# A change to a kernel

A Trainium2 kernel in raw Bass. Each change is traced through the code before it is run; then its result is given, and at the end why.

## The inputs

The reference program's inputs, by name, type and shape:

~~~text
L0_attn_x: float32 [4, 1024, 128]
L0_attn_ln_gamma: float32 [128]
L0_attn_ln_beta: float32 [128]
L0_attn_w_qkv: float32 [128, 384]
L0_attn_b_qkv: float32 [384]
L0_attn_w_out: float32 [128, 128]
L0_attn_b_out: float32 [128]
L0_ffn_W_fc: float32 [512, 128]
L0_ffn_W_proj: float32 [128, 512]
L1_attn_Wq: float32 [128, 128]
L1_attn_bq: float32 [128]
L1_attn_Wk: float32 [128, 128]
L1_attn_bk: float32 [128]
L1_attn_Wv: float32 [128, 128]
L1_attn_bv: float32 [128]
L1_attn_Wo: float32 [128, 128]
L1_attn_bo: float32 [128]
L1_ffn_cn_w1: float32 [128, 128]
L1_ffn_cn_b1: float32 [128]
L1_ffn_cn_w2: float32 [128, 64]
L1_ffn_cn_b2: float32 [64]
L1_ffn_cn_w3: float32 [64, 32]
L1_ffn_cn_b3: float32 [32]
L1_ffn_cn_w4: float32 [32, 1]
L1_ffn_cn_b4: float32 [1]
L1_ffn_gc_w1: float32 [128, 64]
L1_ffn_gc_b1: float32 [64]
L1_ffn_gc_w2: float32 [64, 32]
L1_ffn_gc_b2: float32 [32]
L1_ffn_gc_w3: float32 [32, 1]
L1_ffn_gc_b3: float32 [1]
L1_ffn_adaptive_range: float32 [1]
~~~

## The kernel

This version passes the check below. Parts that the changes do not touch are left out, as marked.

~~~python
from contextlib import ExitStack
import numpy as np
import concourse.bass as bass
from concourse import mybir
F32 = mybir.dt.float32
F32R = mybir.dt.float32r
BF16 = mybir.dt.bfloat16
I32 = mybir.dt.int32
ALU = mybir.AluOpType
ACT = mybir.ActivationFunctionType
AX = mybir.AxisListType
P = 128
B, T, C = 4, 1024, 128
# ... lines 14 to 16 left out
BT = T // P
HALF = 512
HT = HALF // P
G = 4
# ... lines 21 to 38 left out
H1, H2 = C // 2, C // 4
# ... lines 40 to 44 left out
COUPLING_LOADS = 23
# ... lines 46 to 69 left out
def by_columns(nc, out, weight, rows, start=True, stop=True):
    for c in range(0, P, COLUMN):
        ins = nc.tensor.matmul(out[c:c + COLUMN, :], weight[:, c:c + COLUMN], rows, start=start, stop=stop, tile_position=(0, c))
    return ins
class Chain:
    def __init__(self, eng, sem, base=0):
        self.eng, self.sem, self.base, self.n = eng, sem, base, 0
    def mark(self, ins):
        self.n += 1
        ins.then_inc(self.sem, 1)
    def wait(self):
        self.eng.wait_ge(self.sem, self.base + self.n)
    def after(self, ins):
        self.mark(ins)
        self.wait()
# ... lines 85 to 91 left out
RING = 4
# ... lines 93 to 108 left out
            "ident": sb("ident", [P, P]), "ident_bf": sb("ident_bf", [P, P], BF16),
            "mask_kq": sb("mask_kq", [P, P], BF16), "mask_qk": sb("mask_qk", [P, P], BF16),
            "x": sb("x", [P, NT, C]),
            "xn": sb("xn", [P, NT, C]),
# ... lines 113 to 116 left out
            "parts": [sb(f"parts{hf}", [P, 2, 2, HALF], F32R) for hf in range(2)],
# ... lines 118 to 173 left out
    for mask, sign in ((s["mask_kq"], 1), (s["mask_qk"], -1)):
# ... lines 175 to 177 left out
    for hf in range(2):
        tok = slice(T * (B - 1) + HALF * hf, T * (B - 1) + HALF * hf + HALF)
        for z, rows in enumerate((s["q_hl"][0], s["k_hl"][0])):
            sp.dma_start(rows[:, :, tok], s["parts"][hf][:, z, :, :].bitcast(F32)).then_inc(sems[hf], 16)
# ... lines 182 to 209 left out
        ins = pool.tensor_copy(s["vt"][b % 2][:, :, :, :, at:at + D].rearrange("p t g j d -> p (t g) j d"), by_head)
    return ins
def prologue(nc, a, s, x_t):
    M = 2 * B
    with ExitStack() as ctx:
        def sb(name, shape, dt=F32):
            return ctx.enter_context(nc.sbuf_tensor(f"p_{name}", shape, dt))
        def ps(name):
            return ctx.enter_context(nc.psum_tensor(f"p_{name}", [P, HALF], F32))
        sem = Semaphores(nc, s["ctx"], "p_")
# ... lines 220 to 231 left out
        parts, ext = s["early"] + s["parts"], s["ext"]
# ... lines 233 to 243 left out
        stored = [s[f"stored0{n}"] for n in range(4)]
        def h_t(m):
            return s["y"][:, HT * m:HT * m + HT, :].rearrange("p t c -> p (t c)")
        with nc.Block() as block:
            @block.sync
            def _(sp):
                for hf in range(2):
                    tiles = slice(HT * hf, HT * hf + HT)
# ... lines 252 to 316 left out
            def _(act):
# ... lines 318 to 337 left out
                for m in range(M):
# ... lines 339 to 341 left out
                    for z in range(2):
# ... lines 343 to 350 left out
                        nc.scalar.activation(square[hf][:, z, :], pq[hf][z][:, :], ACT.Square,
                                             bias=b_col[:, z:z + 1]).then_inc(squared, 1)
# ... lines 353 to 361 left out
            def _(dve):
# ... lines 363 to 444 left out
                for m in range(2, M):
# ... lines 446 to 450 left out
                    if m in (5, 6):
# ... lines 452 to 456 left out
                        for s2 in range(2):
                            dst, src, add = v_columns(misc, s["vt"][0], s["bv0"], hf, s2)
# ... lines 459 to 471 left out
            def _(pe):
# ... lines 473 to 480 left out
                        ins = nc.tensor.transpose(tr[m % 2][:, t * P:(t + 1) * P], hs[:, HT * m + t, :], s["ident"][:, :])
                    ins.then_inc(tr_ps, 1)
                def norms_of(m):
                    hf = m % 2
                    pe.wait_ge(squared, 2 * m + 2)
                    if m >= 2 and hf == 0:
                        pe.wait_ge(norm_in, m // 2)
                    for z in range(2):
                        at = 2 * KN * hf + KN * z
                        ins = nc.tensor.matmul(pn[at:at + KN, :], s["head_of"][:, :], square[hf][:, z, :],
                                               start=True, stop=True, tile_position=(0, at))
                    ins.then_inc(norm_ps, 1)
# ... lines 493 to 517 left out
                            ins = nc.tensor.transpose(misc[:, n * P:(n + 1) * P], fc[:, n, :], s["ident"][:, :])
# ... lines 519 to 521 left out
                            ins = nc.tensor.transpose(misc[:, n * P:(n + 1) * P], proj[:, n * P:(n + 1) * P], s["ident"][:, :])
# ... lines 523 to 531 left out
                nc.tensor.matmul(tr[0][0:1, 0:P], top[:, :], s["ident"][:, :], start=True, stop=True).then_inc(peak_turned, 1)
def first_row_maxima(nc, a, s):
    with ExitStack() as ctx:
        def sb(name, shape, dt=F32):
            return ctx.enter_context(nc.sbuf_tensor(f"m0_{name}", shape, dt))
        room = {
            "q_now": sb("q_now", [P, P], F32R)[:, :], "k_now": sb("k_now", [P, T], F32R)[:, :],
            "maxima": sb("maxima", [P, NT, H])[:, :, :], "base": sb("base", [P, BT, H])[:, :, :],
            "parts": sb("parts", [P, NT, P // H, H], BF16)[:, :, :, :], "rows": sb("rows", [3 * H, N])[:, :],
            "sc": [ctx.enter_context(nc.psum_tensor(f"m0_sc{n}", [P, T], F32))[:, :] for n in range(G)],
# ... lines 542 to 553 left out
def row_maxima(nc, a, s, layer, room):
    causal = layer == 1
    sem = Semaphores(nc, s["ctx"], f"m{layer}_")
    START = 1
    q_st, k_st = s["q_st"], s["k_st"]
    q_now, k_now, maxima, base, parts, rows, sc = (room[x] for x in ("q_now", "k_now", "maxima", "base", "parts", "rows", "sc"))
# ... lines 560 to 615 left out
    def dve_part(dve):
        if causal:
            dve.wait_ge(room["flagged"], room["flag_count"])
        with dve.If(dve.value_load(s["flag"][0:1, 0:1], min_val=0, max_val=1) > 0):
# ... lines 620 to 630 left out
            with dve.Fori(0, B) as b:
                for gp in range(2):
                    with dve.Fori(0, 2) as gs:
                        with dve.Fori(0, BT) as qt:
# ... lines 635 to 641 left out
                            for i in range(G):
                                source = sc[i]
                                if causal:
                                    source, done = masked, now * (2 * G - 1) + 2 * i + 1
# ... lines 646 to 660 left out
            for b in range(B):
                tiles = slice(b * BT, (b + 1) * BT)
# ... lines 663 to 678 left out
    work.update(stats=sb("stats", [P, HT, 6]), moments=sb("moments", [P, HT, 2]))
# ... lines 680 to 690 left out
        ins = nc.vector.tensor_scalar_add(work["var"][:, :], moments[:, :, 1], EPS)
    else:
        ins = root_step(nc, k - HT - 2, *(work[x][:, :] for x in ("var", "fix", "root", "rstd")))
# ... lines 694 to 696 left out
        ins = nc.vector.tensor_scalar(s["xs1"][:, HT * hf + n, :], s["x"][:, first + n, :], work["moments"][:, n, 0:1],
                                      work["rstd"][:, n:n + 1], ALU.subtract, ALU.mult)
    return ins
def side_fills():
    fills = []
    for b in range(B + 1):
        def fill(kind, batch, hf, *steps):
            fills.append((kind, batch, hf, [PER // 2 * b + at for at in steps]))
# ... lines 705 to 739 left out
def first_attention(nc, a, s, ctx, room):
    S = B * PER
# ... lines 742 to 758 left out
    sem = Semaphores(nc, s["ctx"], "a0_")
    q_st, k_st, vt, parts = s["q_st"], s["k_st"], s["vt"], s["parts"]
    probs = room["ring"]
    own, late = (t[:, :, :, :].bitcast(F32).rearrange("p z n t -> p (z n) t") for t in s["early"])
    hidden = [own[:, f, :] for f in range(FC)]
    on, xs1, norms = s["on"], s["xs1"], s["norms1"]
    turn = [late[:, n, :] for n in range(2)]
    recip = sb("recip", [P, HALF // 32, 2])
    mix = [late[:, 2 + hf, :].rearrange("p (t c) -> p t c", c=C) for hf in range(2)]
# ... lines 768 to 774 left out
    side_tiles = side[:, :].rearrange("p (t c) -> p t c", c=C)
# ... lines 776 to 778 left out
    side_ps, side_in, hid_rdy = sem("side_ps"), sem("side_in"), sem("hid_rdy")
    xs0_rdy, skip_rdy, spiked, th_rdy, gated = (sem(x) for x in ("xs0_rdy", "skip_rdy", "spiked", "th_rdy", "gated"))
    scaled, updated, ln1, xs1_rdy, scaled_w = (sem(x) for x in ("scaled", "updated", "ln1", "xs1_rdy", "scaled_w"))
    sq_rdy = sem("sq_rdy")
    stored = [s[f"stored1{hf}"] for hf in range(2)]
    def tiles(b, hf):
        return slice(BT * b + HT * hf, BT * b + HT * hf + HT)
# ... lines 786 to 804 left out
        for name, slots, wait in (("L0_attn_w_out", s["wo_x"], s["wo_in"]), ("L1_attn_Wo", s["wo_x1"], s["w1_in"])):
# ... lines 806 to 827 left out
    def act_part(act):
        for t in range(S):
            b, gp, qh, gs, kt = place(t)
            if t >= RING:
                act.wait_ge(pv_done, t - RING + 1)
            for pair in range(2):
                unit = 2 * t + pair
                act.wait_ge(scored, unit + 1)
                nc.scalar.activation(probs[t % RING][:, 2 * pair:2 * pair + 2, :], scores[unit % SLOTS][:, :, :],
                                     ACT.Exp).then_inc(expd, 1)
# ... lines 838 to 842 left out
    def pool_part(pool):
        def update(b, hf):
            pool.wait_ge(side_in, fill_index("mix", b, hf) + 1)
            pool.wait_ge(gated, 2 * b + hf + 1)
            pool.tensor_tensor(mix[hf][:, :, :], mix[hf][:, :, :], s["y"][:, tiles(b, hf), :], ALU.mult).then_inc(scaled, 1)
            pool.wait_ge(scaled, 2 * b + hf + 1)
            x = s["x"][:, tiles(b, hf), :]
            pool.tensor_tensor(x, x, mix[hf][:, :, :], ALU.add).then_inc(updated, 1)
        def skips(b):
            for hf in range(2):
                pool.wait_ge(xs0_rdy, 2 * b + hf + 1)
                skip = s["xn"][:, tiles(b, hf), :]
                pool.tensor_tensor(skip, skip, s["bo"][:, 0:1, :].broadcast_to([P, HT, C]), ALU.add).then_inc(skip_rdy, 1)
        def squares(b, hf):
            for f in range(FC):
                pool.wait_ge(side_in, fill_index("fc", b, (hf, f)) + 1)
                pool.tensor_tensor(hidden[f], hidden[f], hidden[f], ALU.mult).then_inc(hid_rdy, 1)
        def norm_squares(b, hf):
            for z in range(2):
                pool.wait_ge(side_in, fill_index("qk"[z], b, hf) + 1)
                if b > 0:
                    pool.wait_ge(side_in, fill_index("norm", b - 1, hf) + 1)
                high = parts[hf][:, z, 0, :].bitcast(F32)
                pool.tensor_tensor(square[hf][:, z, :], high, high, ALU.mult).then_inc(sq_rdy, 1)
# ... lines 867 to 880 left out
    def dve_part(dve):
# ... lines 882 to 913 left out
        def gate(b, hf):
            y = s["y"][:, tiles(b, hf), :]
            dve.wait_ge(th_rdy, 2 * b + hf + 1)
            nc.vector.scalar_tensor_tensor(y, th[hf][:, :, :], 1.0, y, ALU.add, ALU.mult).then_inc(gated, 1)
        def extra(b, r):
            if b == 0 and r == 9:
                dve.wait_ge(s["wo_in"], 16 * (G + 2))
                nc.vector.tensor_scalar_mul(s["wo_x"][:, :], s["wo_x"][:, :], GATE_SCALE)
                nc.vector.tensor_scalar_mul(s["bo"][:, 0, :], s["bo"][:, 0, :], GATE_SCALE).then_inc(scaled_w, 1)
            if b == 0 and r == 13:
                dve.wait_ge(s["w1_in"], 16 * (G + 6))
                nc.vector.tensor_scalar_mul(s["wo_x1"][:, :], s["wo_x1"][:, :], 0.5)
# ... lines 926 to 933 stand in the diff
                        ins = nc.vector.tensor_scalar(s["xn"][:, n, :], s["x"][:, n, :], s["mean"][:, n:n + 1],
                                                      s["skip_r"][:, n:n + 1], ALU.subtract, ALU.mult)
                    if r % 2 == 0:
# ... lines 937 to 943 left out
            for hf, at, own in ((1, 6, b - 1), (0, 29, b)):
                if 0 <= own < B and not (own == B - 1 and hf == 1):
# ... lines 946 to 951 left out
                    if r == at + 2:
                        norm1.wait()
                        normed_half(nc, s, work, first, hf).then_inc(xs1_rdy, 1)
        def evacuate(n, kind, b, hf):
            dve.wait_ge(side_ps, n + 1)
# ... lines 957 to 964 left out
            elif kind == "v0":
                if b >= 2:
                    dve.wait_ge(pv_done, PER * (b - 1))
                for s2 in range(2):
                    dst, src, add = v_columns(side, vt[b % 2], s["bv0"], hf, s2)
# ... lines 970 to 974 left out
                ins = nc.vector.tensor_tensor(mix[hf][:, :, :], side_tiles, s["xn"][:, tiles(b, hf), :], ALU.add)
# ... lines 976 to 981 left out
            elif kind in ("q", "k"):
                z = "qk".index(kind)
                bias = s["b_col1"][:, z:z + 1]
                high, low = parts[hf][:, z, 0, :], parts[hf][:, z, 1, :]
                if b == 0:
                    dve.wait_ge(s[f"stored0{2 + hf}"], 64)
                else:
                    dve.wait_ge(stored[hf], 32 * b)
# ... lines 990 to 993 left out
                ins = nc.vector.tensor_tensor(s["xn"][:, tiles(b, hf), :], side_tiles, s["bv1"][:, :, :], ALU.add)
# ... lines 995 to 1005 left out
    def pe_part(pe):
# ... lines 1007 to 1035 left out
        def piece_of(n, kind, b, hf, piece, pieces):
# ... lines 1037 to 1052 left out
            elif kind == "xt":
                pe.wait_ge(xs1_rdy, 2 * b + hf + 1)
                for t in range(HT):
                    ins = nc.tensor.transpose(side_tiles[:, t, :], xs1[:, HT * hf + t, :], s["ident"][:, :])
# ... lines 1057 to 1067 left out
            if piece == pieces - 1:
                ins.then_inc(side_ps, 1)
# ... lines 1070 to 1082 left out
def load_coupling_weights(sp, a, s):
# ... lines 1084 to 1092 left out
    for hf in range(2):
        wide, narrow = slice(H1 * hf, H1 * hf + H1), slice(H2 * hf, H2 * hf + H2)
        loads += [(cn["w3"][wide, narrow], a["L1_ffn_cn_w3"]), (cn["b2"][wide, :], column("L1_ffn_cn_b2"))]
    for q in range(P // H2):
        rows = slice(H2 * q, H2 * q + H2)
        loads += [(cn["w4"][rows, :], a["L1_ffn_cn_w4"]), (cn["b3"][rows, :], column("L1_ffn_cn_b3"))]
    assert len(loads) == COUPLING_LOADS
    for dst, src in loads:
        sp.dma_start(dst, src).then_inc(s["cn_in"], 16)
STREAMS = 2
# ... lines 1103 to 1111 stand in the diff
        return ctx.enter_context(nc.sbuf_tensor(f"n_{name}", shape, dt))
    sem = Semaphores(nc, s["ctx"], "n_")
    ROUNDS = STREAMS * CYCLES
    OWN = B - 1
    Q = P // 4
    w1, w2, w3, w4, b1, b2, b3, g1, g2, g3, gb1, gb2, scalars = (s["cn"][name] for name in (
        "w1", "w2", "w3", "w4", "b1", "b2", "b3", "g1", "g2", "g3", "gb1", "gb2", "scalars"))
    parts, on, xs1, norms = s["parts"], s["on"], s["xs1"], s["norms1"]
    w4_all, g3_all = sb("w4_all", [P, P]), sb("g3_all", [H2, P])
    half_b, sign, ranged = sb("half_b", [P, 2]), sb("sign", [P, 1]), sb("ranged", [P, 1])
    slope, lift, floor = sb("slope", [P, 1]), sb("lift", [P, 1]), sb("floor", [P, 1])
    above, inverse = sb("above", [P, 2]), sb("inverse", [P, 1])
    warm = sb("warm", [P, 2])
    mean = sb("mean", [P, B])
    u1, u2 = sb("gu1", [H1, B]), sb("gu2", [H2, B])
    gf, offset = sb("gf", [P, B]), sb("offset", [P, B])
    ring = room["ring"]
    h1 = [ring[0][:, 2 * k:2 * k + 2, :] for k in range(2)]
    h2, h3 = ring[1][:, 0:2, :], ring[1][:, 2, :]
# ... lines 1131 to 1137 stand in the diff
    top, peak = sb("top", [2 * KN, 1]), sb("peak", [1, 2 * KN])
    ps = pa, pb = room["ps"]
    layered, squashed = (sem.many(x, STREAMS) for x in ("layered", "squashed"))
    twisted = room["twisted"]
# ... lines 1142 to 1148 stand in the diff
    xt = s["y"][:, :, :].rearrange("p t c -> p (t c)")
    def state(b):
        return xt[:, T * b:T * b + T]
    def half(b, hf):
        return xt[:, T * b + HALF * hf:T * b + HALF * hf + HALF]
    def tiles(hf):
        return slice(BT * OWN + HT * hf, BT * OWN + HT * hf + HT)
    def by_tile(bank):
        return bank.rearrange("p (t c) -> p t c", c=C)
# ... lines 1158 to 1163 left out
    def ps_count(name):
        return SIDE_PS.index(name) + 1
    def act_count(name):
        return SIDE_ACT.index(name) + 1
    def dve_count(name):
        return SIDE_DVE.index(name) + 1
    attended = room["attended"]
    room["drained"] = (squashed[(ROUNDS - 1) % 2], squash_count(ROUNDS - 1, "t1"))
    def sp_part(sp):
# ... lines 1173 to 1177 left out
            sp.dma_start(s["q_st"][own, :, :].bitcast(F32), s["one_ext"].rearrange("(g j) t -> j g t", g=NG)).then_inc(ext_in, 16)
        for hf in range(2):
            sp.wait_ge(stored[hf], 32 * (B - 1))
        for gp in range(2):
# ... lines 1182 to 1191 stand in the diff
        sp.wait_ge(ext_in, 16 * 6)
    def pool_part(pool):
        def squares(hf):
            for z in range(2):
                pool.wait_ge(side_act, act_count(f"{'qk'[z]}3{hf}"))
                high = parts[hf][:, z, 0, :].bitcast(F32)
                pool.tensor_tensor(square[hf][:, z, :], high, high, ALU.mult).then_inc(sq_rdy, 1)
# ... lines 1199 to 1206 stand in the diff
    def act_part(act):
        def gelu(n, name, out, source, bias):
            z = n % 2
            nc.scalar.activation(out, source, ACT.Gelu, bias=bias[:, 0:1]).then_inc(squashed[z], 1)
        def first_layer(n, k):
            act.wait_ge(layered[n % 2], layer_count(n, f"w1b{k}"))
            gelu(n, f"g1b{k}", h1[k][:, :, :], ps[n % 2][:, 2 * k:2 * k + 2, :], b1)
        def second_layer(n):
            act.wait_ge(layered[n % 2], layer_count(n, "w2b1"))
            gelu(n, "g2", h2[:, :, :], ps[n % 2][:, 0:2, :], b2)
# ... lines 1217 to 1219 left out
        def couple(n, k):
            z = n % 2
            t = th[z][k][:, :, :]
            if k == 0:
                act.wait_ge(layered[z], layer_count(n, "w4"))
                if n < 2:
                    act.wait_ge(const, 2)
            nc.scalar.activation(t, ps[z][:, 2 * k:2 * k + 2, :], ACT.Tanh, bias=half_b[:, 0:1],
# ... lines 1228 to 1248 stand in the diff
            if k < 2:
                u, gb = ((u1, gb1), (u2, gb2))[k]
                nc.scalar.activation(u[:, cols], bank[0:u.shape[0], 0:2], ACT.Gelu, bias=gb[:, 0:1]).then_inc(gact, 1)
                return
            act.wait_ge(const, 2)
            nc.scalar.activation(gf[:, cols], bank[:, 0:2], ACT.Tanh, bias=half_b[:, 1:2], scale=0.5).then_inc(gact, 1)
            act.wait_ge(gact, 3 * z + 3)
            nc.scalar.activation(offset[:, cols], gf[:, cols], ACT.Identity, bias=floor[:, 0:1],
                                 scale=lift[:, 0:1]).then_inc(offs, 1)
        act.wait_ge(s["cn_in"], 16 * COUPLING_LOADS)
# ... lines 1259 to 1279 stand in the diff
            if n == 1:
# ... lines 1281 to 1304 stand in the diff
        def sums(hf):
            dve.wait_ge(side_act, act_count(f"xt3{hf}"))
            ch.mark(nc.vector.reduce_sum(s["xn_sums"][:, 2 * OWN + hf:2 * OWN + hf + 1], half(OWN, hf), axis=AX.X))
        def means(z):
            cols = slice(2 * z, 2 * z + 2)
            ch.after(nc.vector.reduce_sum(mean[:, cols], s["xn_sums"][:, 4 * z:4 * z + 4].rearrange("p (b t) -> p b t", b=2),
                                          axis=AX.X))
            nc.vector.tensor_scalar_mul(mean[:, cols], mean[:, cols], 1.0 / T).then_inc(mean_rdy, 1)
        def twist(n, k):
            z = n % 2
            out, t = state(2 * z + k), th[z][k][:, :, :].rearrange("p h t -> p (h t)")
            moved = change[k].rearrange("p h t -> p (h t)")
            if n < 2 and k == 0:
# ... lines 1318 to 1324 stand in the diff
                                                     out[src, :], ALU.add, ALU.mult)
            links.after(ins)
# ... lines 1327 to 1349 stand in the diff
        ins = nc.vector.tensor_tensor(mix[:, :, :], by_tile(pb[:, 1, :]), s["xn"][:, tiles(1), :], ALU.add)
        ins.then_inc(side_dve, 1)
        dve.wait_ge(side_dve, dve_count("mix31"))
        norm.after(nc.vector.tensor_tensor(mix[:, :, :], mix[:, :, :], s["y"][:, tiles(1), :], ALU.mult))
        norm.after(nc.vector.tensor_tensor(s["x"][:, tiles(1), :], s["x"][:, tiles(1), :], mix[:, :, :], ALU.add))
        for k in range(HALF_NORM_OPS):
# ... lines 1356 to 1366 stand in the diff
        twist(0, 0)
        flagged = Chain(dve, peaks)
# ... lines 1369 to 1375 stand in the diff
                dve.wait_ge(side_dve, dve_count("n31"))
                flagged.mark(nc.vector.reduce_max(top[:, :], norms[:, :], axis=AX.X))
        dve.wait_ge(peak_turned, 1)
        flagged.after(nc.vector.tensor_copy(peak[:, :], pb[0:1, 3, 0:2 * KN]))
        flagged.after(nc.vector.tensor_tensor(peak[:, 0:H], peak[:, 0:H], peak[:, KN:KN + H], ALU.mult))
        flagged.after(nc.vector.reduce_max(peak[:, H:H + 1], peak[:, 0:H], axis=AX.X))
# ... lines 1382 to 1385 left out
        dve.wait_ge(*room["drained"])
        nc.vector.memset(room["o_ps"], 0.0).then_inc(room["o_clear"], 1)
        twist(ROUNDS - 1, 1)
    def pe_part(pe):
        def first_layer(n, k):
            z = n % 2
            if n >= 2:
                pe.wait_ge(twisted[z], batch_count(n - 2, k))
            for hf in range(2):
                ins = nc.tensor.matmul(ps[z][:, 2 * k + hf, :], w1[:, :], half(2 * z + k, hf), start=True, stop=True)
            ins.then_inc(layered[z], 1)
        def second_layer(n, k):
            z = n % 2
            pe.wait_ge(squashed[z], squash_count(n, f"g1b{k}"))
            for hf in range(2):
                ins = nc.tensor.matmul(ps[z][H1 * hf:H1 * hf + H1, k, :], w2[:, :], h1[k][:, hf, :],
                                       start=True, stop=True, tile_position=(0, H1 * hf))
            ins.then_inc(layered[z], 1)
# ... lines 1404 to 1410 left out
        def last_layer(n):
            z = n % 2
            pe.wait_ge(squashed[z], squash_count(n, "g3"))
            if n == 0:
                pe.wait_ge(const, 2)
            if n == 1:
                pe.wait_ge(gact, 6)
# ... lines 1418 to 1422 left out
        def global_layer(z, k, bank):
            cols = slice(2 * z, 2 * z + 2)
            if k == 0:
                pe.wait_ge(mean_rdy, z + 1)
            else:
                pe.wait_ge(gact, 3 * z + k)
            if k == 2:
# ... lines 1430 to 1448 stand in the diff
                ins = nc.tensor.matmul(bank[KN * z:KN * z + KN, :], s["head_of"][:, :], square[hf][:, z, :],
                                       start=True, stop=True, tile_position=(0, KN * z))
            ins.then_inc(side_ps, 1)
        pe.wait_ge(s["cn_in"], 16 * COUPLING_LOADS)
        pe.wait_ge(*attended["side_in"])
        pe.wait_ge(*attended["slots"][1])
# ... lines 1455 to 1489 stand in the diff
                    pe.wait_ge(side_dve, dve_count("n31"))
                last_layer(n - 1)
            if n == 1:
                pe.wait_ge(side_dve, dve_count("n30"))
            first_layer(n, 1)
            second_layer(n, 0)
            second_layer(n, 1)
# ... lines 1497 to 1504 stand in the diff
                pe.wait_ge(peaks, 1)
                nc.tensor.matmul(pb[0:1, 3, 0:2 * KN], top[:, :], s["ident"][0:2 * KN, 0:2 * KN], start=True,
                                 stop=True).then_inc(peak_turned, 1)
            third_layer(n)
            if n == 1:
                global_layer(1, 1, pb[:, 3, :])
                global_layer(1, 2, pb[:, 3, :])
        pe.wait_ge(peaks, 2)
# ... lines 1513 to 1519 left out
def causal_steps():
    steps = []
    for gp in range(2):
        for qh in range(2):
# ... lines 1524 to 1531 left out
            for n, (pieces, masked) in enumerate(blocks):
                steps.append((gp, qh, pieces, masked, n == 0, n == len(blocks) - 1))
    return steps
def second_fills(per):
    fills = []
    for b in range(B + 1):
# ... lines 1538 to 1543 stand in the diff
        if b < B:
            fill("z", b, 0, 6)
            fill("z", b, 1, 7)
            fill("mix", b, 0, 15)
    return fills
def second_attention(nc, a, s, out_t, ctx, room):
    plan = causal_steps()
    PER1 = len(plan)
    S = B * PER1
# ... lines 1553 to 1568 left out
    sem = Semaphores(nc, s["ctx"], "a1_")
    q_st, k_st, vt, on = s["q_st"], s["k_st"], s["vt"], s["on"]
    probs = room["ring"]
    turn = [s["ext"][0][:, HALF * n:HALF * n + HALF] for n in range(2)]
# ... lines 1573 to 1579 stand in the diff
    staged = s["staged"][1]
    scored, expd, pv_done, masked = sem("scored"), sem("expd"), sem("pv_done"), sem("masked")
    o_clear, o_free, end_link, on_rdy = room["o_clear"], sem("o_free"), sem("end_link"), sem("on_rdy")
    side_ps, side_in, th_rdy, gated = sem("side_ps"), sem("side_in"), sem("th_rdy"), sem("gated")
# ... lines 1584 to 1586 left out
    kept = sem.many("kept", 2)
    def tiles(b, hf):
        return slice(BT * b + HT * hf, BT * b + HT * hf + HT)
# ... lines 1590 to 1592 left out
    def sp_part(sp):
# ... lines 1594 to 1597 left out
        def keep(b, hf):
            sp.wait_ge(updated, 2 * b + hf + 1)
            sp.dma_start(out_t[:, tiles(b, hf), :], s["x"][:, tiles(b, hf), :]).then_inc(kept[hf], 16)
        for hf in range(2):
# ... lines 1602 to 1610 left out
        for k in range(2):
            sp.wait_ge(tailed[k], 1)
            sp.dma_start(out_t[:, tail_tiles(k), :], s["x"][:, tail_tiles(k), :]).then_inc(kept[k], 16)
        sp.wait_ge(kept[0], 16 * (B + 1))
        sp.wait_ge(kept[1], 16 * B)
    def act_part(act):
        for t in range(S):
            b, r = divmod(t, PER1)
            if t == 2:
                act.wait_ge(twisted[0], 2 * CYCLES)
            if t >= RING:
                act.wait_ge(pv_done, t - RING + 1)
            for pair in range(2):
                unit = 2 * t + pair
                act.wait_ge(scored, unit + 1)
                nc.scalar.activation(probs[t % RING][:, 2 * pair:2 * pair + 2, :],
                                     scores[unit % SLOTS][:, :, :], ACT.Exp).then_inc(expd, 1)
            for hf in range(2):
                if r == TANH_AT[hf]:
# ... lines 1630 to 1632 left out
                    nc.scalar.activation(th[hf][:, :, :], s["y"][:, tiles(b, hf), :], ACT.Tanh, scale=0.5).then_inc(th_rdy, 1)
    def pool_part(pool):
        def update(b, hf):
            pool.wait_ge(side_in, fill_index("mix", b, hf) + 1)
            pool.wait_ge(gated, 2 * b + hf + 1)
            pool.tensor_tensor(mix[hf][:, :, :], mix[hf][:, :, :], s["y"][:, tiles(b, hf), :], ALU.mult).then_inc(scaled, 1)
            pool.wait_ge(scaled, 2 * b + hf + 1)
            x = s["x"][:, tiles(b, hf), :]
            pool.tensor_tensor(x, x, mix[hf][:, :, :], ALU.add).then_inc(updated, 1)
# ... lines 1642 to 1651 left out
        for t in range(S):
# ... lines 1653 to 1661 left out
            if b == B - 1 and r == 24:
                pool.wait_ge(gated, 2 * B)
                pool.tensor_tensor(mix[1][:, :, :], s["y"][:, tiles(b, 1), :], s["bo"][:, 1:2, :].broadcast_to([P, HT, C]),
                                   ALU.mult).then_inc(lifted, 1)
                pool.wait_ge(lifted, 1)
                x = s["x"][:, tiles(b, 1), :]
                pool.tensor_tensor(x, x, mix[1][:, :, :], ALU.add).then_inc(lifted, 1)
# ... lines 1669 to 1672 left out
        pool.tensor_tensor(x, x, mix[1][:, 0:2, :], ALU.add).then_inc(tailed[0], 1)
    def dve_part(dve):
        ends = Chain(dve, end_link)
        def lift(e):
# ... lines 1677 to 1691 left out
        def evacuate(n, kind, b, hf):
            dve.wait_ge(side_ps, n + 1)
            if kind == "v":
                nc.vector.tensor_tensor(s["xn"][:, tiles(b, hf), :], side_tiles, s["bv1"][:, :, :], ALU.add).then_inc(side_in, 1)
            elif kind == "z":
                nc.vector.tensor_copy(s["y"][:, tiles(b, hf), :], side_tiles).then_inc(side_in, 1)
            elif kind == "mix":
                if b > 0:
                    dve.wait_ge(updated, 2 * (b - 1) + hf + 1)
                nc.vector.tensor_tensor(mix[hf][:, :, :], side_tiles, s["bo"][:, 1:2, :].broadcast_to([P, HT, C]),
                                        ALU.add).then_inc(side_in, 1)
# ... lines 1703 to 1711 left out
        def gain(k):
# ... lines 1713 to 1716 left out
            nc.vector.tensor_tensor(mix[1][:, 2 * k:2 * k + 2, :], banks, s["y"][:, tail_tiles(k), :], ALU.mult).then_inc(gained, 1)
# ... lines 1718 to 1739 left out
        nc.vector.tensor_tensor(x, x, mix[1][:, 2:4, :], ALU.add).then_inc(tailed[1], 1)
    def pe_part(pe):
        def score(t):
# ... lines 1743 to 1748 left out
            for unit in (2 * t, 2 * t + 1):
                if unit >= SLOTS:
                    pe.wait_ge(expd, unit - SLOTS + 1)
                elif unit == SLOTS - 1:
                    pe.wait_ge(*room["freed"][0])
# ... lines 1754 to 1802 left out
        def piece_of(n, kind, b, hf, piece, pieces):
            if piece == 0:
                pe.wait_ge(side_in, n)
            if kind == "z":
                pe.wait_ge(twisted[b // 2], 2 * (CYCLES - 1) + b % 2 + 1)
                for t in range(HT):
                    ins = nc.tensor.transpose(side_tiles[:, t, :], s["y"][:, BT * b + HT * hf + t, :], s["ident"][:, :])
# ... lines 1810 to 1816 stand in the diff
                    ins = by_columns(nc, side_tiles[:, t, :], on[hf][:, t * P:(t + 1) * P], s["wo_x1"][:, :])
            if piece == pieces - 1:
                ins.then_inc(side_ps, 1)
        for pair in range(LAST):
# ... lines 1821 to 1837 left out
def attentions(nc, a, s, out_t):
    with ExitStack() as ctx:
        def sb(name, shape, dt=F32):
            return ctx.enter_context(nc.sbuf_tensor(f"c_{name}", shape, dt))
        sem = Semaphores(nc, s["ctx"], "c_")
        ring = sb("ring", [P, RING * G, HALF])
        flat = ring[:, :, :].rearrange("p n t -> p (n t)")
# ... lines 1845 to 1851 stand in the diff
        }
        at = N + NT * P // 2
        room.update({
            "rows": flat[0:3 * H, 0:N], "allowed": flat[:, at:at + 2 * T - P],
            "parts": flat[:, N:at].bitcast(BF16).rearrange("p (n r h) -> p n r h", r=P // H, h=H),
            "q_now": sb("q_now", [P, P], F32R)[:, :], "k_now": s["parts"][0][:, 0, :, :].rearrange("p n t -> p (n t)"), "masked": s["ext"][1][:, :],
# ... lines 1858 to 1917 left out
    for name, value in [(n, inputs[n]) for n in _INS] + list(position_rows().items()):
# ... lines 1919 to 1925 left out
~~~

## The check

Each version is built for the chip and then run in the instruction-level simulator with its race detector on. The run must end, and the outputs must be finite and agree with the reference within bounds. A version can fail by a data race, a semaphore race, a deadlock, NaN or inf, wrong values, a read of memory that it has not written, or a refusal by the build. The simulator fills memory that was never written with NaN and refuses most reads of bytes that still belong to an earlier tile.

## Change 1, to the kernel above

~~~diff
--- before.py
+++ after.py
@@ -926,8 +926,10 @@
                 nc.vector.tensor_scalar_mul(s["bo"][:, 1, :], s["bo"][:, 1, :], 0.5)
                 nc.vector.tensor_scalar_mul(s["w1"][:, 0, :], s["w1"][:, 0, :], SCALE)
                 nc.vector.tensor_scalar_mul(s["b_col1"][:, 0:1], s["b_col1"][:, 0:1], SCALE).then_inc(scaled_w, 1)
-            if b > 0 and r == 1:
+            if b > 0 and r == (0 if b == B else 1):
                 gate(b - 1, 1)
+            if b == 1 and r == 3:
+                room["constants"](dve)
             if b < B:
                 if 1 <= r <= HT:
                     for n in (BT * b + 2 * r - 2, BT * b + 2 * r - 1):
@@ -1103,9 +1105,9 @@
 TINY = 1.0e-12
 LAYERS = ("w1b0", "w1b1", "w2b0", "w2b1", "w3", "w4")
 SQUASHES = ("g1b0", "g1b1", "g2", "g3", "t0", "t1")
-SIDE_PS = ("xt30", "mix31", "q30", "k30", "xt31", "v30", "n30", "q31", "k31", "n31")
-SIDE_ACT = ("xt30", "q30", "k30", "xt31", "raw_q31", "q31", "raw_k31", "k31")
-SIDE_DVE = ("mix31", "q30", "k30", "v30", "n30", "n31")
+SIDE_PS = ("xt30", "mix31", "q30", "k30", "xt31", "n30", "q31", "k31", "n31")
+SIDE_ACT = ("xt30", "raw_q30", "q30", "raw_k30", "k30", "xt31", "raw_q31", "q31", "raw_k31", "k31")
+SIDE_DVE = ("mix31", "n30", "n31")
 FLAG_OPS = 5
 def middle(nc, a, s, ctx, room):
     def sb(name, shape, dt=F32):
@@ -1131,7 +1133,7 @@
     th = [[ring[2][:, 2 * k:2 * k + 2, :] for k in range(2)], room["th1"]]
     change = [s["early"][0][:, k, :, :].bitcast(F32) for k in range(2)]
     late = s["early"][1][:, :, :, :].bitcast(F32).rearrange("p z n t -> p (z n) t")
-    mix, xt31 = late[:, 0, :].rearrange("p (t c) -> p t c", c=C), room["xt31"]
+    mix, kept = late[:, 0, :].rearrange("p (t c) -> p t c", c=C), room["kept"]
     raw = [late[:, 2 + z, :] for z in range(2)]
     square = [s["ext"][0][:, HALF * hf:HALF * hf + HALF].bitcast(BF16).rearrange("p (z t) -> p z t", z=2) for hf in range(2)]
     work = half_norm_tiles(sb)
@@ -1142,7 +1144,7 @@
     side_ps, side_act, side_dve = sem("side_ps"), sem("side_act"), sem("side_dve")
     const, mean_rdy, gps, gact, offs = (sem(x) for x in ("const", "mean_rdy", "gps", "gact", "offs"))
     chain, twist_link, norm1 = sem("chain"), sem("twist_link"), sem("norm1")
-    peaks, low_rdy = room["flagged"], sem("low_rdy")
+    peaks, low_rdy, const_link = room["flagged"], sem("low_rdy"), sem("const_link")
     xs1_rdy, saved, sq_rdy, peak_turned = (sem(x) for x in ("xs1_rdy", "saved", "sq_rdy", "peak_turned"))
     ext_in = sem("ext_in")
     stored = [s[f"stored1{hf}"] for hf in range(2)]
@@ -1182,10 +1184,7 @@
             load_pair(sp, s, 1, 0, gp, s["staged"][1][gp])
         for hf in range(2):
             for z in range(2):
-                if hf == 0:
-                    sp.wait_ge(side_dve, dve_count(f"{'qk'[z]}30"))
-                else:
-                    sp.wait_ge(low_rdy, z + 1)
+                sp.wait_ge(low_rdy, 2 * hf + z + 1)
                 rows = (s["q_hl"][1], s["k_hl"][1])[z]
                 tok = slice(T * OWN + HALF * hf, T * OWN + HALF * hf + HALF)
                 sp.dma_start(rows[:, :, tok], parts[hf][:, z, :, :].bitcast(F32)).then_inc(stored[hf], 16)
@@ -1199,8 +1198,10 @@
         pool.wait_ge(*attended["pv_done"])
         pool.wait_ge(*attended["side_in"])
         squares(0)
+        pool.wait_ge(xs1_rdy, 1)
+        pool.tensor_copy(kept[0], half(OWN, 0)).then_inc(saved, 1)
         pool.wait_ge(side_act, act_count("xt31"))
-        pool.tensor_copy(xt31, half(OWN, 1)).then_inc(saved, 1)
+        pool.tensor_copy(kept[1], half(OWN, 1)).then_inc(saved, 1)
         for b in range(2):
             spread(pool, s, b)
         squares(1)
@@ -1228,21 +1229,16 @@
                                  scale=0.5).then_inc(squashed[z], 1)
         def turned_in(hf):
             act.wait_ge(side_ps, ps_count(f"xt3{hf}"))
-            nc.scalar.copy(half(OWN, hf), pb[:, 0, :]).then_inc(side_act, 1)
-        def high(z, hf, bank):
+            nc.scalar.copy(half(OWN, hf), pb[:, (0, 3)[hf], :]).then_inc(side_act, 1)
+        def copy_and_high(z, hf, bank):
             act.wait_ge(side_ps, ps_count(f"{'qk'[z]}3{hf}"))
             if z == 0:
                 act.wait_ge(stored[hf], 32 * OWN)
-            nc.scalar.activation(parts[hf][:, z, 0, :], bank, ACT.Identity,
-                                 bias=s["b_col1"][:, z:z + 1]).then_inc(side_act, 1)
-        def copy_and_high(z):
-            bank = ps[z][:, 3, :]
-            act.wait_ge(side_ps, ps_count(f"{'qk'[z]}31"))
-            if z == 0:
-                act.wait_ge(stored[1], 32 * OWN)
+            if hf == 1:
+                act.wait_ge(low_rdy, z + 1)
             bias = s["b_col1"][:, z:z + 1]
             nc.scalar.activation(raw[z], bank, ACT.Identity, bias=bias).then_inc(side_act, 1)
-            nc.scalar.activation(parts[1][:, z, 0, :], bank, ACT.Identity, bias=bias).then_inc(side_act, 1)
+            nc.scalar.activation(parts[hf][:, z, 0, :], bank, ACT.Identity, bias=bias).then_inc(side_act, 1)
         def global_layer(z, k, bank):
             cols = slice(2 * z, 2 * z + 2)
             act.wait_ge(gps, 3 * z + k + 1)
@@ -1259,21 +1255,23 @@
         nc.scalar.activation(warm[:, :], scalars[:, 0:2], ACT.Gelu)
         first_layer(0, 0)
         turned_in(0)
-        global_layer(0, 0, pb[:, 1, :])
         first_layer(0, 1)
-        high(0, 0, pb[:, 2, :])
-        global_layer(0, 1, pb[:, 1, :])
+        copy_and_high(0, 0, pb[:, 2, :])
         second_layer(0)
-        high(1, 0, pb[:, 3, :])
+        global_layer(0, 0, pa[:, 3, :])
+        copy_and_high(1, 0, pb[:, 3, :])
         for n in range(1, ROUNDS):
             third_layer(n - 1)
             if n == 1:
-                global_layer(0, 2, pb[:, 1, :])
-                turned_in(1)
+                global_layer(0, 1, pa[:, 3, :])
             if n == 2:
                 global_layer(1, 2, pb[:, 3, :])
             first_layer(n, 0)
+            if n == 1:
+                global_layer(0, 2, pa[:, 3, :])
             couple(n - 1, 0)
+            if n == 1:
+                turned_in(1)
             couple(n - 1, 1)
             first_layer(n, 1)
             second_layer(n)
@@ -1281,24 +1279,37 @@
                 global_layer(1, 0, pb[:, 3, :])
                 global_layer(1, 1, pb[:, 3, :])
             if n in (2, 3):
-                copy_and_high(n - 2)
+                copy_and_high(n - 2, 1, ps[n % 2][:, 3, :])
         third_layer(ROUNDS - 1)
+        nc.scalar.activation(warm[:, :], half_b[:, :], ACT.Exp)
         couple(ROUNDS - 1, 0)
         couple(ROUNDS - 1, 1)
-        nc.scalar.activation(warm[:, :], half_b[:, :], ACT.Exp)
+    def constants(dve):
+        ch = Chain(dve, const_link)
+        dve.wait_ge(s["cn_in"], 16 * COUPLING_LOADS)
+        nc.vector.tensor_copy(g3_all[:, :], g3[:, :].broadcast_to([H2, P])).then_inc(const, 1)
+        for q, value in enumerate((1.0, -1.0, -1.0, 1.0)):
+            ch.mark(nc.vector.memset(sign[Q * q:Q * q + Q, :], value))
+        ch.after(nc.vector.tensor_scalar_mul(ranged[:, :], scalars[:, 2:3], 0.3))
+        ch.mark(nc.vector.tensor_scalar(above[:, 0:1], ranged[:, :], TINY, None, ALU.max))
+        ch.mark(nc.vector.tensor_scalar(above[:, 1:2], ranged[:, :], -TINY, None, ALU.min))
+        ch.after(nc.vector.tensor_scalar(ranged[:, :], ranged[:, :], 0.0, None, ALU.is_ge))
+        ch.after(nc.vector.tensor_tensor(above[:, 0:1], above[:, 0:1], above[:, 1:2], ALU.subtract))
+        ch.after(nc.vector.scalar_tensor_tensor(ranged[:, :], above[:, 0:1], ranged[:, :], above[:, 1:2], ALU.mult, ALU.add))
+        ch.after(nc.vector.reciprocal(inverse[:, :], ranged[:, :]))
+        ch.mark(nc.vector.tensor_tensor(slope[:, :], ranged[:, :], sign[:, :], ALU.mult))
+        ch.mark(nc.vector.tensor_scalar_mul(floor[:, :], inverse[:, :], 0.1))
+        ch.after(nc.vector.tensor_tensor(lift[:, :], inverse[:, :], scalars[:, 2:3], ALU.mult))
+        nc.vector.tensor_scalar_mul(lift[:, :], lift[:, :], 0.7)
+        nc.vector.tensor_copy(w4_all[:, :], w4[:, :].broadcast_to([P, P]))
+        nc.vector.tensor_scalar_mul(half_b[:, :], scalars[:, 0:2], 0.5).then_inc(const, 1)
+    room["constants"] = constants
     def dve_part(dve):
         ch, links, norm = Chain(dve, chain), Chain(dve, twist_link), Chain(dve, norm1)
-        def low(z, hf, bank):
+        def low(z, hf):
             dve.wait_ge(side_act, act_count(f"{'qk'[z]}3{hf}"))
-            nc.vector.scalar_tensor_tensor(parts[hf][:, z, 1, :], bank, s["b_col1"][:, z:z + 1],
-                                           parts[hf][:, z, 0, :].bitcast(F32), ALU.add, ALU.subtract).then_inc(side_dve, 1)
-        def low31(z):
-            dve.wait_ge(side_act, act_count(f"{'qk'[z]}31"))
-            nc.vector.tensor_tensor(parts[1][:, z, 1, :], raw[z], parts[1][:, z, 0, :].bitcast(F32),
+            nc.vector.tensor_tensor(parts[hf][:, z, 1, :], raw[z], parts[hf][:, z, 0, :].bitcast(F32),
                                     ALU.subtract).then_inc(low_rdy, 1)
-        def values(hf, bank):
-            dve.wait_ge(side_ps, ps_count(f"v3{hf}"))
-            nc.vector.tensor_tensor(s["xn"][:, tiles(hf), :], by_tile(bank), s["bv1"][:, :, :], ALU.add).then_inc(side_dve, 1)
         def norm_peak(hf, bank):
             dve.wait_ge(side_ps, ps_count(f"n3{hf}"))
             nc.vector.reduce_max(norms[:, 2 * OWN + hf:2 * OWN + hf + 1], bank[0:2 * KN, :], axis=AX.X).then_inc(side_dve, 1)
@@ -1318,7 +1329,7 @@
                 dve.wait_ge(offs, z + 1)
             dve.wait_ge(squashed[z], squash_count(n, f"t{k}"))
             if n == 1 and k == 1:
-                dve.wait_ge(saved, 1)
+                dve.wait_ge(saved, 2)
             low_half, high_half = slice(0, P // 2), slice(P // 2, P)
             for dst, src in ((low_half, high_half), (high_half, low_half)):
                 ins = nc.vector.scalar_tensor_tensor(moved[dst, :], t[src, :], offset[src, 2 * z + k:2 * z + k + 1],
@@ -1327,23 +1338,6 @@
             nc.vector.scalar_tensor_tensor(out, moved, slope[:, 0:1], out, ALU.mult, ALU.add).then_inc(twisted[z], 1)
         dve.wait_ge(*attended["side_in"])
         means(0)
-        dve.wait_ge(s["cn_in"], 16 * COUPLING_LOADS)
-        nc.vector.tensor_copy(g3_all[:, :], g3[:, :].broadcast_to([H2, P])).then_inc(const, 1)
-        for q, value in enumerate((1.0, -1.0, -1.0, 1.0)):
-            ch.mark(nc.vector.memset(sign[Q * q:Q * q + Q, :], value))
-        ch.after(nc.vector.tensor_scalar_mul(ranged[:, :], scalars[:, 2:3], 0.3))
-        ch.mark(nc.vector.tensor_scalar(above[:, 0:1], ranged[:, :], TINY, None, ALU.max))
-        ch.mark(nc.vector.tensor_scalar(above[:, 1:2], ranged[:, :], -TINY, None, ALU.min))
-        ch.after(nc.vector.tensor_scalar(ranged[:, :], ranged[:, :], 0.0, None, ALU.is_ge))
-        ch.after(nc.vector.tensor_tensor(above[:, 0:1], above[:, 0:1], above[:, 1:2], ALU.subtract))
-        ch.after(nc.vector.scalar_tensor_tensor(ranged[:, :], above[:, 0:1], ranged[:, :], above[:, 1:2], ALU.mult, ALU.add))
-        ch.after(nc.vector.reciprocal(inverse[:, :], ranged[:, :]))
-        ch.mark(nc.vector.tensor_tensor(slope[:, :], ranged[:, :], sign[:, :], ALU.mult))
-        ch.mark(nc.vector.tensor_scalar_mul(floor[:, :], inverse[:, :], 0.1))
-        ch.after(nc.vector.tensor_tensor(lift[:, :], inverse[:, :], scalars[:, 2:3], ALU.mult))
-        nc.vector.tensor_scalar_mul(lift[:, :], lift[:, :], 0.7)
-        nc.vector.tensor_copy(w4_all[:, :], w4[:, :].broadcast_to([P, P]))
-        nc.vector.tensor_scalar_mul(half_b[:, :], scalars[:, 0:2], 0.5).then_inc(const, 1)
         dve.wait_ge(*attended["skip_rdy"])
         dve.wait_ge(*attended["gated"])
         dve.wait_ge(side_ps, ps_count("mix31"))
@@ -1356,11 +1350,10 @@
             half_norm_op(nc, norm, s, work, BT * OWN + HT, k)
         norm.wait()
         normed_half(nc, s, work, BT * OWN + HT, 1).then_inc(xs1_rdy, 1)
-        low(0, 0, pb[:, 2, :])
-        low(1, 0, pb[:, 3, :])
         sums(0)
-        values(0, pb[:, 2, :])
-        norm_peak(0, pb[:, 3, :])
+        low(0, 0)
+        low(1, 0)
+        norm_peak(0, pb[:, 2, :])
         sums(1)
         ch.wait()
         means(1)
@@ -1369,7 +1362,7 @@
         for n in range(2, ROUNDS):
             twist(n - 2, 1)
             if n in (3, 4):
-                low31(n - 3)
+                low(n - 3, 1)
             twist(n - 1, 0)
             if n == ROUNDS - 2:
                 norm_peak(1, pa[:, 3, :])
@@ -1430,19 +1423,14 @@
                 pe.wait_ge(const, 1)
             weight, rows, width = ((g1, mean, H1), (g2, u1, H2), (g3_all, u2, P))[k]
             nc.tensor.matmul(bank[0:width, 0:2], weight[:, :], rows[:, cols], start=True, stop=True).then_inc(gps, 1)
-        def turn_in(hf):
+        def turn_in(hf, bank):
             if hf == 1:
                 pe.wait_ge(xs1_rdy, 1)
             for t in range(HT):
-                ins = nc.tensor.transpose(pb[:, 0, t * P:(t + 1) * P], xs1[:, HT * hf + t, :], s["ident"][:, :])
+                ins = nc.tensor.transpose(bank[:, t * P:(t + 1) * P], xs1[:, HT * hf + t, :], s["ident"][:, :])
             ins.then_inc(side_ps, 1)
         def rows_of(z, hf, source, bank):
             nc.tensor.matmul(bank, s["w1"][:, z, :], source, start=True, stop=True).then_inc(side_ps, 1)
-        def values(hf, source, bank):
-            for t in range(HT):
-                ins = nc.tensor.matmul(bank[:, t * C:(t + 1) * C], source[:, t * P:(t + 1) * P], s["w1"][:, 2, :],
-                                       start=True, stop=True)
-            ins.then_inc(side_ps, 1)
         def norms_of(hf, bank):
             pe.wait_ge(sq_rdy, 2 * hf + 2)
             for z in range(2):
@@ -1455,35 +1443,33 @@
         first_layer(0, 0)
         pe.wait_ge(*attended["xs1_rdy"])
         pe.wait_ge(*attended["slots"][2])
-        turn_in(0)
-        first_layer(0, 1)
+        turn_in(0, pb[:, 0, :])
         pe.wait_ge(*attended["on_rdy"])
         for t in range(HT):
             ins = nc.tensor.matmul(pb[:, 1, t * C:(t + 1) * C], on[1][:, t * P:(t + 1) * P], s["wo_x"][:, :],
                                    start=True, stop=True)
         ins.then_inc(side_ps, 1)
+        first_layer(0, 1)
         second_layer(0, 0)
-        pe.wait_ge(side_dve, dve_count("mix31"))
-        global_layer(0, 0, pb[:, 1, :])
         pe.wait_ge(side_act, act_count("xt30"))
         rows_of(0, 0, half(OWN, 0), pb[:, 2, :])
-        global_layer(0, 1, pb[:, 1, :])
         second_layer(0, 1)
+        global_layer(0, 0, pa[:, 3, :])
         rows_of(1, 0, half(OWN, 0), pb[:, 3, :])
         third_layer(0)
-        global_layer(0, 2, pb[:, 1, :])
-        turn_in(1)
+        global_layer(0, 1, pa[:, 3, :])
+        pe.wait_ge(side_dve, dve_count("mix31"))
+        first_layer(1, 0)
+        global_layer(0, 2, pa[:, 3, :])
+        pe.wait_ge(gact, 3)
         last_layer(0)
+        pe.wait_ge(side_act, act_count("k30"))
+        turn_in(1, pb[:, 3, :])
+        norms_of(0, pb[:, 2, :])
         pe.wait_ge(side_act, act_count("xt31"))
-        pe.wait_ge(gact, 3)
         for n in range(1, ROUNDS):
-            first_layer(n, 0)
-            if n == 1:
-                pe.wait_ge(side_dve, dve_count("q30"))
-                values(0, half(OWN, 0), pb[:, 2, :])
-                pe.wait_ge(side_dve, dve_count("k30"))
-                norms_of(0, pb[:, 3, :])
-            else:
+            if n > 1:
+                first_layer(n, 0)
                 if n in (3, 4):
                     pe.wait_ge(side_act, act_count(f"{'qk'[n - 3]}31"))
                 if n == ROUNDS - 1:
@@ -1497,8 +1483,8 @@
             if n == 1:
                 global_layer(1, 0, pb[:, 3, :])
             if n in (2, 3):
-                pe.wait_ge(saved, 1)
-                rows_of(n - 2, 1, xt31, ps[n % 2][:, 3, :])
+                pe.wait_ge(saved, 2)
+                rows_of(n - 2, 1, kept[1], ps[n % 2][:, 3, :])
             if n == 4:
                 norms_of(1, pa[:, 3, :])
             if n == ROUNDS - 1:
@@ -1538,6 +1524,7 @@
         def fill(kind, batch, hf, *pairs):
             fills.append((kind, batch, hf, [per // 2 * b + at for at in pairs]))
         if b == 0:
+            fill("v", B - 1, 0, 2)
             fill("v", B - 1, 1, 3)
         if 0 < b < B:
             fill("mix", b - 1, 1, 4)
@@ -1573,7 +1560,7 @@
     recip = sb("recip", [P, HALF // 32, 2])
     mix = [s["ext"][1][:, HALF * hf:HALF * hf + HALF].rearrange("p (t c) -> p t c", c=C) for hf in range(2)]
     th = [s["xs1"][:, HT * hf:HT * hf + HT, :] for hf in range(2)]
-    twisted, xt31 = room["twisted"], room["xt31"]
+    twisted, kept_xt = room["twisted"], room["kept"]
     scores, o_ps, side = room["scores"], room["o_ps"], room["side"]
     side_tiles = side[:, :].rearrange("p (t c) -> p t c", c=C)
     tail_banks = [scores[t // 2][:, t % 2, 0:C] for t in range(HT)]
@@ -1810,7 +1797,7 @@
             elif kind == "v":
                 pe.wait_ge(*room["freed"][1])
                 for t in range(HT):
-                    ins = by_columns(nc, side_tiles[:, t, :], xt31[:, t * P:(t + 1) * P], s["w1"][:, 2, :])
+                    ins = by_columns(nc, side_tiles[:, t, :], kept_xt[hf][:, t * P:(t + 1) * P], s["w1"][:, 2, :])
             else:
                 pe.wait_ge(on_rdy, 2 * b + hf + 1)
                 for t in range(HT):
@@ -1845,7 +1832,7 @@
         late = s["early"][1][:, :, :, :].bitcast(F32).rearrange("p z n t -> p (z n) t")
         ps = [ctx.enter_context(nc.psum_tensor(f"c_ps{z}", [P, 4, HALF], F32))[:, :, :] for z in range(2)]
         room = {
-            "ring": [ring[:, G * n:G * n + G, :] for n in range(RING)], "xt31": late[:, 1, :], "ps": ps,
+            "ring": [ring[:, G * n:G * n + G, :] for n in range(RING)], "kept": [late[:, hf, :] for hf in range(2)], "ps": ps,
             "scores": [ps[0][:, 0:2, :], ps[0][:, 2:4, :], ps[1][:, 0:2, :]], "o_ps": ps[1][:, 2, :], "side": ps[1][:, 3, :],
             "th1": [sb(f"th1{k}", [P, 2, HALF])[:, :, :] for k in range(2)], "o_clear": sem("o_clear"), "twisted": sem.many("twisted", 2),
             "flagged": sem("flagged"), "flag_count": FLAG_OPS,
~~~

### Trace

1. Hunks in order.
   - `extra`: the `gate(b - 1, 1)` for `b == B` moves from r 1 to r 0, and `room["constants"](dve)` is added at b 1, r 3.
   - `SIDE_PS`, `SIDE_ACT`, `SIDE_DVE`: names change.
   - `xt31` becomes `kept`, two slices `late[:, 0]` and `late[:, 1]`. `mix` stays on `late[:, 0]`.
   - `const_link` is a new semaphore.
   - SP stores wait on `low_rdy` 1..4.
   - Pool saves both halves.
   - ACT: `copy_and_high` serves both halves, `global_layer(0, ·)` reads `pa` bank 3, `turned_in(1)` reads `pb` bank 3, and the Exp warm-up moves.
   - `constants` leaves middle's `dve_part`; `low` is merged; `values` goes.
   - PE is reordered, and `first_layer(1, 0)` is hoisted.
   - Second attention gains fill `v`, B-1, 0 at pair 2.

2. Do the three name lists match issue order?
   - PE issues turn_in(0), the `wo_x` product, rows q, rows k, turn_in(1), norms_of(0), then q31 at n=2, k31 at n=3 and norms at n=4. That is xt30, mix31, q30, k30, xt31, n30, q31, k31, n31: counts 1..9 agree.
   - ACT issues turned_in(0), two increments per `copy_and_high(z, 0, ·)`, turned_in(1), then two each at n=2 and n=3: 10 names, same order.
   - DVE increments `side_dve` for mix31, `norm_peak(0)` and `norm_peak(1)`: 3.
   - `low_rdy` goes low(0,0)=1, low(1,0)=2, low(0,1)=3, low(1,1)=4, and SP waits `2 * hf + z + 1`. All agree.

3. `kept[0]` and `mix` are the same bytes. Can Pool overwrite `mix` while DVE still uses it?
   - The last reader is the add into `s["x"]`, issued through `norm.after`, which waits. `normed_half(...).then_inc(xs1_rdy, 1)` follows.
   - Pool has `pool.wait_ge(xs1_rdy, 1)` before `tensor_copy(kept[0], ...)`.
   - Its source `half(OWN, 0)` was written by turned_in(0). `squares(0)` has already waited for k30, count 5, which is past xt30.
   - `saved` then reaches 2, and twist(1, 1), which rewrites state 3, waits for 2. That line closes the rewrite against both of Pool's copies.

4. `raw[z]` is `late[:, 2 + z]`, first attention's `mix[z]`. It is now written much earlier. Is Pool's `update` finished?
   - ACT writes after q30, which needs xt30. PE issues xt30 after `attended["xs1_rdy"]`, the normalised half of batch 3. That normalisation reads the updated `s["x"]`, so DVE must follow `updated` 7, whose update read `mix[0]`; 6 covers `mix[1]`.
   - The DVE wait itself is in left-out lines, but the old x read needed it too.
   - Reuse for hf 1: `act.wait_ge(low_rdy, z + 1)` follows low(z, 0)'s read of `raw[z]`. Ordered.
   - `parts[0]` is reused only after `stored[0]` reaches 32 * OWN = 96.

5. `pa` bank 3 on PE.
   - first_layer(0, 1) fills banks 2 and 3. second_layer(0, 1) waits g1b1, so ACT has read them before `global_layer(0, 0, pa[:, 3, :])`.
   - Each later global layer waits `gact` 1, then 2; `pe.wait_ge(gact, 3)` precedes last_layer(0), which fills all four banks.
   - third_layer's bank is unseen. The code already held q31 in bank 3 of the stream across third_layer, with PE's q31 wait coming only in a later trip, so its bank is another one. The page on PSUM puts collisions at bank and quadrant, so separate banks are clean.

6. `pb` banks.
   - first_layer(1, 0) takes banks 0 and 1. xt30 in bank 0 was waited on through `side_act`, and mix31 in bank 1 through `side_dve`.
   - turn_in(1) takes bank 3 and norms_of(0) bank 2, after k30, whose count follows both ACT reads of k and of q.
   - first_layer(1, 1) takes banks 2 and 3 after xt31 (ACT) and n30 (DVE). Nothing is left unread.

7. Is there a cycle through the reordering?
   - ACT: g1b0, xt30, g1b1, q30, g2, global 0, k30, g3, global 1, first_layer(1, 0), global 2, t0, xt31, t1.
   - PE: w1b0, xt30, mix31, w1b1, w2b0, q30, w2b1, global 0, k30, w3, global 1, w1 of stream 1, global 2, w4, xt31, n30, then waits xt31.
   - Each ACT item needs PE items earlier in PE's list than anything PE waits for from a later ACT item.
   - norms_of(0) needs `sq_rdy` 2, from Pool after k30. turn_in(1) needs DVE's `xs1_rdy`, which depends on mix31 only.
   - DVE: xs1_rdy, sums(0), low twice, n30, sums(1) on xt31, means(1), twist(0, 0). None waits on PE's n=1 trip until means are out. No cycle.

8. Stream counts: in stream 1 w1b0 still precedes w1b1. `if n > 1` guards first_layer(n, 0) and last_layer(n - 1), and the n=1 copies of both are hoisted exactly once. Layer counts hold.

9. `constants`: who sets `room["constants"]`, and who fills its inputs?
   - `middle` reads `room["attended"]` in its body, so its body runs after first_attention's. The DVE closure runs when the block is built. That call order is left out.
   - Its tiles are middle's own, with no alias. `ch` waits put each read after the write it needs through lift; `const` still ends at 2.
   - DVE now waits `cn_in` 16 * 23 = 368 inside batch 1. Where SP calls `load_coupling_weights` is not printed, so a hang from a late call cannot be shown.

10. The moved gate waits `th_rdy` 8. The tail's calls to `extra(B, 0)` and the tanh position are left out; nothing printed shows a missing trip. ACT's Exp warm-up reads `half_b` after an earlier `const` wait; the page on ScalarE lists tanh in the exp set.

11. New fill `v`, B-1, 0.
   - PE reads `kept_xt[0]`. In middle PE waited `saved` 2, so the bytes are written.
   - `freed[1]` guards the side bank, and what frees it comes from middle, ahead of second attention on each queue.
   - `evacuate` writes `xn` tiles (3, 0). Its earlier use there, the layer-0 mix of batch 3 half 0, is done by then.
   - The next fill waits `side_in` n, which rises to 1. The consumer on Pool is unseen, but half 1 at pair 3 comes later in the same counter, so a wait on it covers half 0.
   - `kept` in second attention names semaphores; the tile is `kept_xt`, so there is no clash.

12. Forecast: every printed buffer, bank and count closes. The riskiest new access is Pool's write of `kept[0]` over `mix`, closed by `pool.wait_ge(xs1_rdy, 1)`. What remains is a hang if the coupling loads or the tail's gate sit too late in unseen lines; no printed line supports that. A pass is expected.

Verdict before the run: it passes the check (chance of passing: 77 in 100).

### Result

The version passed the check. It also gave the right result on a Trainium2 chip.

## Why change 1 passed

A near version failed with a data race:

~~~text
PsumBankConflict: PSUM bank conflict (core 0): Activation READ(c_ps1) and the earlier DVE READ(c_ps1) both use PSUM bank 6, partitions 0-31, and nothing orders them: the earlier instruction is DVE instruction #726 and engine Activation is only synchronized with DVE instructions through #722.
Prior Instruction I-5127 : DVE TensorReduce wait:S[n_side_ps]>=6 out=[dt.float32@norms1_set+6:[[8, 64], [1, 1]]] in=[dt.float32@c_ps1_set+1024:[[2048, 64], [1, 512]]] op=AluOpType.max axis=AxisListType.X  update:S[n_side_dve]++1
[cut]
~~~

From that version to this one:

~~~diff
--- before.py
+++ after.py
@@ -1467,5 +1467,4 @@
         turn_in(1, pb[:, 3, :])
         norms_of(0, pb[:, 2, :])
-        second_layer(1, 0)
         pe.wait_ge(side_act, act_count("xt31"))
         for n in range(1, ROUNDS):
@@ -1480,6 +1479,5 @@
                 pe.wait_ge(side_dve, dve_count("n30"))
             first_layer(n, 1)
-            if n > 1:
-                second_layer(n, 0)
+            second_layer(n, 0)
             second_layer(n, 1)
             if n == 1:
~~~

The PE reordering could most easily have broken at `pb` bank 2. There `norms_of(0, pb[:, 2, :])` is read by DVE in `norm_peak(0, pb[:, 2, :])`, and then `first_layer(1, 1)` reuses banks 2 and 3.

PE issues `pe.wait_ge(side_dve, dve_count("n30"))`, `first_layer(n, 1)`, then `second_layer(n, 0)`. `LAYERS` counts `w1b1` before `w2b0`, so ACT's wait for `w1b1` is met only after DVE's read and the new matmul.

The near version called `second_layer(1, 0)` before the loop. That needs only `g1b0`, and its increment of `layered[1]` could pass for `w1b1`. ACT's `first_layer(1, 1)` could then read banks 2 and 3 with no order against DVE, before their new data.

The message names DVE's TensorReduce, `wait:S[n_side_ps]>=6` (n30's place in `SIDE_PS`), at `c_ps1_set+1024`: 1024 fp32 is two banks, so bank 2 of `pb`. The other side is an Activation READ whose id is cut, likely that gelu.

The deciding rule comes from the code: a wait for fewer than all of a counted semaphore's equal increments identifies them only by order. That two reads collide is stated by the message and by the Trainium skill's PSUM page.

The trace in hindsight. Step 6 is right that PE's `first_layer(1, 1)` follows n30, but that holds in the near version too, so it does not decide the result. Step 8 closed the stream counts on w1b0 before w1b1 and did not check that w2b0 comes after w1b1, the order the near version broke.

Step 7 is false in "which depends on mix31 only": DVE also passes `attended["side_in"]`, `attended["skip_rdy"]` and `attended["gated"]` before that `xs1_rdy`. The lack of a cycle still stands.

Steps 4, 9, 10 and 11 rested partly on left-out lines. The run settles the doubts about a late `load_coupling_weights` and the gate's `th_rdy` 8: neither hangs.

To carry over. When a producer's step is hoisted past another that increments the same counting semaphore, check that each consumer's count still belongs to the step it means, and that PSUM bank reuse ordered through that wait, read against read included, still holds.
